# A change to a kernel

A Trainium2 kernel in raw Bass. Each change is traced through the code before it is run; then its result is given, and at the end why.

## The inputs

From the reference program:

~~~python
kernel_name = 'mk_macaron_d2_jaxref_r8_ffe9b1'
~~~

The reference program's inputs, by name, type and shape:

~~~text
L0_attn_x: float32 [4, 1024, 128]
L0_attn_W_in: float32 [128, 1056]
L0_attn_A_log: float32 [32]
L0_attn_dt_bias: float32 [32]
L0_attn_B_norm_bias: float32 [1, 64]
L0_attn_C_norm_bias: float32 [1, 64]
L0_attn_W_out: float32 [256, 128]
L0_ffn_Wg: float32 [128, 8]
L0_ffn_bg: float32 [8]
L0_ffn_W1: float32 [8, 128, 512]
L0_ffn_b1: float32 [8, 512]
L0_ffn_W2: float32 [8, 512, 128]
L0_ffn_b2: float32 [8, 128]
L1_attn_Wq: float32 [128, 128]
L1_attn_bq: float32 [128]
L1_attn_Wk: float32 [128, 128]
L1_attn_bk: float32 [128]
L1_attn_Wv: float32 [128, 128]
L1_attn_bv: float32 [128]
L1_attn_Wo: float32 [128, 128]
L1_attn_bo: float32 [128]
L1_ffn_base_w: float32 [128, 128]
L1_ffn_base_b: float32 [128]
L1_ffn_gate_w: float32 [10, 128]
L1_ffn_lora_A: float32 [8, 16, 128]
L1_ffn_lora_B: float32 [8, 128, 16]
~~~

## The kernel

This version passes the check below. Parts that the changes do not touch are left out, as marked.

~~~python
from contextlib import ExitStack
import numpy as np
import concourse.bass as bass
from concourse import mybir
ALU = mybir.AluOpType
ACT = mybir.ActivationFunctionType
F32 = mybir.dt.float32
F16 = mybir.dt.float16
I32 = mybir.dt.int32
AX_X = mybir.AxisListType.X
P = 128
D = 128
BATCHES, TIME = 4, 1024
TILES = BATCHES * TIME // P
BATCH_TILES = TIME // P
GROUP = 4
GROUPS = TILES // GROUP
# ... lines 18 to 21 left out
    def link(self, ins):
        ins.then_inc(self.sem, 1)
        self.n += 1
        self.eng.wait_ge(self.sem, self.base + self.n)
# ... lines 26 to 30 left out
class Core:
    def __init__(self, nc, ctx, x_in, consts):
# ... lines 33 to 37 left out
        self.rstd = ctx.enter_context(nc.sbuf_tensor("ln_rstd", [P, TILES], F32))
        self.tmp1 = ctx.enter_context(nc.sbuf_tensor("ln_tmp1", [P, TILES], F32))
        self.tmp2 = ctx.enter_context(nc.sbuf_tensor("ln_tmp2", [P, TILES], F32))
        self.minus_half = ctx.enter_context(nc.sbuf_tensor("minus_half", [P, 256], F32))
# ... lines 42 to 58 left out
    def sem(self, name):
        return self.ctx.enter_context(self.nc.semaphore(name))
# ... lines 61 to 80 left out
    def ln_stats(self, dve, chain, var_ready, rstd_ready):
# ... lines 82 to 97 left out
        rstd = self.rstd[:]
# ... lines 99 to 114 left out
    shape = [P, TILES, E]
# ... lines 116 to 130 left out
class ExpertRows:
    def __init__(self, core):
        nc, E, H = core.nc, Experts.E, Experts.H
# ... lines 134 to 139 left out
class Experts:
    E, H, HC = 8, 512, 4
    Y_SCALE = 4096.0
    TOP = 16384.0
    def __init__(self, core, ctx, a, consts, shared, layer):
        nc = core.nc
        self.consts, self.layer = consts, layer
        def sb(name, shape, dt=F32):
            return ctx.enter_context(nc.sbuf_tensor(f"experts{self.layer}_{name}", shape, dt))
        self.Wg, self.bg = a["L0_ffn_Wg"], a["L0_ffn_bg"]
        self.W1, self.b1, self.W2, self.b2 = a["L0_ffn_W1"], a["L0_ffn_b1"], a["L0_ffn_W2"], a["L0_ffn_b2"]
# ... lines 151 to 153 left out
        self.b2_all = sb("b2", [P, self.E, D])
# ... lines 155 to 174 left out
    def part(self, n):
# ... lines 176 to 189 left out
        self.core, nc = core, core.nc
# ... lines 191 to 225 left out
class Preparation:
    def __init__(self, core, ctx, w):
        self.core, self.w = core, w
        nc = self.nc = core.nc
        def sb(name, shape, dt=F32):
            return ctx.enter_context(nc.sbuf_tensor(f"prep_{name}", shape, dt))
# ... lines 232 to 246 left out
        self.scaled, self.high_ready, self.low_ready = sem("scaled"), sem("high_ready"), sem("low_ready")
# ... lines 248 to 255 left out
    def pool_ones(self, pool):
        g_ = self.nc.gpsimd
# ... lines 258 to 260 left out
    def pool_lows(self, pool):
        g_, w = self.nc.gpsimd, self.w
# ... lines 263 to 319 left out
def moe_ffn(core, tag, w, combine, after=None):
    core.next_stage()
    nc = core.nc
    v, s, t, g_ = nc.vector, nc.scalar, nc.tensor, nc.gpsimd
    E, HC = w.E, w.HC
# ... lines 325 to 330 left out
    with ExitStack() as ctx:
        def sb(name, shape, dt=F32):
            return ctx.enter_context(nc.sbuf_tensor(f"{tag}_{name}", shape, dt))
# ... lines 334 to 338 left out
        with ExitStack() as rctx:
            def rsb(name, shape, dt=F32):
                return rctx.enter_context(nc.sbuf_tensor(f"{tag}_{name}", shape, dt))
# ... lines 342 to 357 left out
            at = rsb("at", [P, 2, TILES])
# ... lines 359 to 371 left out
            dve_chain, var_ready, rstd_ready = sem("dve_chain"), sem("var_ready"), sem("rstd_ready")
            y_ready, y_turned, yT_ready, scored, logits_ready = (sem("y_ready"), sem("y_turned"), sem("yT_ready"),
# ... lines 374 to 380 left out
            with nc.Block() as block:
# ... lines 382 to 392 left out
                def _(sp):
# ... lines 394 to 401 left out
                    for q in range(4):
                        part = slice(q * TILES // 4, (q + 1) * TILES // 4)
# ... lines 404 to 410 left out
                def _(dve):
# ... lines 412 to 424 left out
                    def low_rows(g):
                        tiles = slice(g * GROUP, (g + 1) * GROUP)
# ... lines 427 to 429 left out
                    def take_logits(g):
                        tiles = slice(g * GROUP, (g + 1) * GROUP)
# ... lines 432 to 517 left out
                def _(pe):
                    def turn(g):
                        pe.wait_ge(y_ready, g + 1)
# ... lines 521 to 552 left out
                def _(act):
# ... lines 554 to 556 left out
                    s.activation(core.warm[:], core.minus_half[:, 0:1], ACT.Exp).then_inc(core.passed, 1)
                    if prep:
                        prep.act_bias(act)
                    for g in range(GROUPS):
                        act.wait_ge(y_ready, g + 1)
# ... lines 562 to 567 left out
                    s.activation(gap[:, 1], gap[:, 0], ACT.Exp).then_inc(exp_ready, 1)
                    if prep:
                        prep.act_scale(act)
        SC = w.scales
        with ExitStack() as ectx:
            def esb(name, shape, dt=F32):
                return ectx.enter_context(nc.sbuf_tensor(f"{tag}_{name}", shape, dt))
# ... lines 575 to 581 left out
            ps_o = ectx.enter_context(nc.psum_tensor(f"{tag}_ps_o", [P, 2, 512], F32))
# ... lines 583 to 591 left out
            with nc.Block() as block:
# ... lines 593 to 657 left out
                def _(act):
                    s.copy(ident16[:], core.ident[:]).then_inc(ident_ready, 1)
                    s.activation(core.warm[:], core.minus_half[:, 0:1], ACT.Gelu).then_inc(core.passed, 1)
# ... lines 661 to 666 left out
                    def gelu(i):
                        e = owners[i]
                        for c in range(HC):
# ... lines 670 to 673 left out
                            s.activation(hT[:, i % 2, c, :], ps_h[:, i % 2, c, :], ACT.Gelu,
                                         bias=w.b1T[:, bass.ds(e * HC + c, 1)], scale=SC[:, 6:7]).then_inc(h_ready, 1)
# ... lines 676 to 684 left out
                def _(dve):
                    owners = load_owners(dve)
                    def halves(i):
                        if i >= 2:
                            dve.wait_ge(out_done, i - 1)
                        for n in range(2):
                            part = slice(n * HC // 2, (n + 1) * HC // 2)
# ... lines 692 to 695 left out
                            v.scalar_tensor_tensor(h16[:, i % 2, 1, part], hT[:, i % 2, part], SC[:, 5:6],
                                                   h16[:, i % 2, 0, part], ALU.mult, ALU.subtract).then_inc(low_ready, 1)
# ... lines 698 to 722 left out
def interleave(streams):
    waiting = []
    def put(order, start, stream):
        at = next(stream, None)
        if at is not None:
            waiting.append((start + at, order, start, stream))
# ... lines 729 to 734 left out
class Uses:
    GAP = 0.1
    def __init__(self, banks, full, free, streams):
        self.banks, self.full, self.free, self.place, self.taken = banks, full, free, {}, 0
        self.streams = streams = {name: (start + 1e-4 * n, steps) for n, (name, (start, steps)) in enumerate(streams.items())}
        self.moves, self.move = {name: [] for name in streams}, {}
        read, at, moved = [0.0] * len(banks), {name: 0 for name in streams}, {name: 0.0 for name in streams}
# ... lines 742 to 757 left out
    def at(self, name, step):
        return self.streams[name][0] + step + max([0.0] + [move for write, move in self.moves[name] if write <= step])
    def moving(self, name, stream):
        for step in stream:
            yield self.at(name, step) if not isinstance(step, tuple) else self.streams[name][0] + step[0] + self.move[step[1]]
# ... lines 763 to 769 left out
    def written(self, ins, key):
        ins.then_inc(self.full[self.place[key] % len(self.banks)], 1)
    def wait(self, eng, key):
        n, b = divmod(self.place[key], len(self.banks))
        eng.wait_ge(self.full[b], n + 1)
        return self.banks[b]
    def read(self, ins, key):
        ins.then_inc(self.free[self.place[key] % len(self.banks)], 1)
# ... lines 778 to 789 left out
RMS_EPS = 1e-6
# ... lines 791 to 813 left out
def ssm(core, tag, a, consts, combine):
    core.next_stage()
    nc = core.nc
    NT, H, N, R, PD = BATCH_TILES, 32, 64, 2, 8
    DI = H * PD
    XR = DI * R
    K_X, K_V, SLOTS, RAW = 7, 5, 12, 288
    SCALE = float((N * R) ** -0.5)
    W_in, W_out = a["L0_attn_W_in"], a["L0_attn_W_out"]
    DP = W_in.shape[1]
    v, s_, t_, g_ = nc.vector, nc.scalar, nc.tensor, nc.gpsimd
    with ExitStack() as ctx:
        def sb(name, shape, dt=F32):
            return ctx.enter_context(nc.sbuf_tensor(f"{tag}_{name}", shape, dt))
# ... lines 828 to 831 left out
        sums = sb("sums", [P, 8, P])
        shift = sb("shift", [P, 2, P])
        masks = sb("masks", [P, 4, BLOCK])
        A_b = sb("A_b", [P, H])
        bias_b = sb("bias_b", [P, H])
        norm_b = sb("norm_b", [P, 3, N])
        y = sb("y", [P, GROUP, D])
        yT = sb("yT", [P, NT * P])
# ... lines 840 to 848 stand in the diff
        outp = sb("outp", [P, SLOTS, 8, H])
        xw = sb("xw", [P, SLOTS, K_X, H])
        X = sb("X", [P, 2, K_X, XR])
        near = sb("near", [P, 2, 4, R, BLOCK])
        far = sb("far", [P, 2, R, P - BLOCK])
        Y6 = sb("Y6", [P, 6, DI])
        ysum = sb("ysum", [P, DI])
        u = sb("u_out", [P, 2, DI])
        usq = sb("usq", [P, DI])
        uT = sb("uT", [P, 2, 2, P])
        uss = sb("uss", [P, 2])
        ums = sb("ums", [P, 2])
        urs = sb("urs", [P, 2])
        bct = sb("bct", [P, 2, 2, P])
        state = sb("state", [P, 2, DI])
        bank = ctx.enter_context(nc.psum_tensor(f"{tag}_ps", [P, 4, 512], F32))
# ... lines 865 to 872 stand in the diff
        def slots(g):
            return slice(g % 3 * GROUP, g % 3 * GROUP + GROUP)
        def before(g):
            return (g - 3) * GROUP + GROUP
        PERIOD, NORM = 12, 28
        FIRST = 99.5
        K = [FIRST + PERIOD * n for n in range(TILES)]
        C_AT = [K[b * NT] - (58 if b else 50) for b in range(BATCHES)]
        G_AT = [C_AT[g // 2] - (46 if g % 2 else 68 if g else 49.5) for g in range(GROUPS)]
# ... lines 882 to 895 left out
        uses = Uses([ring[:, i, :] for i in range(4)], [sem(f"full{i}") for i in range(4)], [sem(f"free{i}") for i in range(4)], streams)
        def moving(name, stream):
            return 0, uses.moving(name, stream)
        def tile_columns(j):
            return slice(j * P, (j + 1) * P)
        def wait_inputs(eng, n):
# ... lines 902 to 904 left out
            eng.wait_ge(S["w_ready"], g + 1)
        with nc.Block() as block:
            @block.sync
            def _(sp):
                for dst, src in ((win[:], W_in), (wout[:], W_out.rearrange("(i p) d -> p i d", p=P)),
# ... lines 910 to 915 left out
                    sp.dma_start(dst, src).then_inc(S["loaded"], 16)
            @block.tensor
            def _(pe):
                def project(g):
                    yield NORM + 6
                    pe.wait_ge(S["y_ready"], g + 1)
                    ps = uses.take(pe, ("g", g, "y"))
                    for j in range(GROUP):
                        ins = t_.transpose(ps[:, tile_columns(j)], y[:, j, :], core.ident[:])
                    uses.written(ins, ("g", g, "y"))
                    for j in range(GROUP):
                        yield NORM + 10 + 1.5 * j
                        uses.wait_read(pe, ("g", g, "y"))
                        pe.wait_ge(S["loaded"], LOADS)
                        ps = uses.take(pe, ("g", g, j))
                        uses.written(t_.matmul(ps[:, 0:RAW], yT[:, tile_columns(g % 2 * GROUP + j)], win[:, DI + XR:DP],
                                               start=True, stop=True), ("g", g, j))
# ... lines 933 to 941 left out
                def coefficients(b):
                    for n in range(4):
                        yield 13 + 1.3 * n
                        pe.wait_ge(S["coef_in"], b + 1)
# ... lines 946 to 953 left out
                    thm = flat(sm["thm"][:])
# ... lines 955 to 962 left out
                    vn = flat(sm["vn"][:])
# ... lines 964 to 966 left out
                def turn(n):
                    yield -18
                    pe.wait_ge(S["rot_ready"], n // GROUP + 1)
# ... lines 970 to 976 left out
                def dots(n):
                    yield -14
                    uses.wait_read(pe, ("t", n))
                    if n:
                        pe.wait_ge(S["near_ready"], n)
                        pe.wait_ge(S["far_ready"], n)
                    for r in range(R):
                        if r:
                            yield -13
                            pe.wait_ge(S["s_done"], 2 * n + 1)
# ... lines 987 to 993 left out
                        ins.then_inc(S["s_done"], 1)
# ... lines 995 to 1004 left out
                def near_level(n, o, k, x, r, start, stop):
                    for m in range(0, P, BLOCK):
                        rows = slice(m, m + BLOCK)
                        ins = t_.matmul(o[rows], near[rows, n % 2, k, r, :], weighed(n, x, r, rows), start=start, stop=stop,
                                        skip_group_check=True)
                    return ins
                def levels(n):
                    yield 0
                    pe.wait_ge(S["near_ready"], n + 1)
                    pe.wait_ge(S["far_ready"], n + 1)
# ... lines 1015 to 1021 stand in the diff
                            near_level(n, ps_o[0][:, 0:DI], k, k, r, k == 0 and r == 0, k == 1 and r == 1)
                    for r in range(R):
                        ins = near_level(n, ps_o[0][:, DI:], 2, 2, r, r == 0, r == 1)
# ... lines 1025 to 1031 stand in the diff
                            t_.matmul(ps_o[2][m + 32:m + 64, 0:DI], far[m:m + 32, n % 2, r, 0:32],
                                      weighed(n, 5, r, slice(m, m + 32)), start=(r == 0), stop=(r == 1), skip_group_check=True)
                    for r in range(R):
                        ins = t_.matmul(ps_o[1][64:128, DI:], far[0:64, n % 2, r, 32:96], weighed(n, 4, r, slice(0, 64)),
                                        start=(r == 0), stop=(r == 1), skip_group_check=True)
                    ins.then_inc(S["o_done"], 1)
                    pe.wait_ge(S["state_ready"], n + 1)
                    t_.matmul(ps_o[2][:, DI:], flat(bct[:, n % 2, 1:2, :]), state[:, n % 2, :], start=True, stop=True,
                              skip_group_check=True).then_inc(S["o_done"], 1)
# ... lines 1041 to 1060 left out
            def _(act):
                def project(g):
                    b, h = g // 2, g % 2
                    tiles = slice(h * GROUP, (h + 1) * GROUP)
                    yield NORM + 4
                    act.wait_ge(S["rstd"], 2 * g + 2)
                    if g:
                        uses.wait(act, ("g", g - 1, "y"))
                    for j in range(GROUP):
                        n = slice(g * GROUP + j, g * GROUP + j + 1)
                        ins = s_.activation(y[:, j, :], core.x[:, g * GROUP + j, :], ACT.Identity, bias=core.tmp1[:, n], scale=core.rstd[:, n])
                    ins.then_inc(S["y_ready"], 1)
                    yield NORM + 8, ("g", g, "y")
                    ps = uses.wait(act, ("g", g, "y"))
                    if g >= 2:
                        uses.wait(act, ("x", g - 2, 5))
                    uses.read(s_.copy(yT[:, h * GROUP * P:(h + 1) * GROUP * P], ps), ("g", g, "y"))
                    for j in range(GROUP):
                        yield NORM + 12 + 1.5 * j, ("g", g, j)
                        ps = uses.wait(act, ("g", g, j))
# ... lines 1081 to 1092 stand in the diff
                        yield 1.3 * n + 2, ("x", g, k)
                        ps = uses.wait(act, ("x", g, k))
                        if g >= 3:
                            act.wait_ge(S["u_ready"], before(g))
                        if k < 4:
                            ins = s_.activation(zx[:, base + k, 0:512], ps, ACT.Silu)
                        else:
                            two = slice(base + 2 * (k - 4), base + 2 * (k - 4) + 2)
                            ins = s_.activation(zx[:, two, 512:768], ps.rearrange("p (t c) -> p t c", t=2), ACT.Silu)
                        uses.read(ins, ("x", g, k))
                def coefficients(b):
                    yield 1.6
                    act.wait_ge(S["dt_in_ready"], b + 1)
                    s_.activation(sm["e"][:], sm["u"][:], ACT.Exp).then_inc(S["dt_exp"], 1)
                    if b == 0:
                        act.wait_ge(S["loaded"], LOADS)
                        s_.activation(A_b[:], A_b[:], ACT.Exp).then_inc(S["A_ready"], 1)
                    act.wait_ge(S["lam_in_ready"], b + 1)
                    s_.activation(sm["el"][:], sm["lam"][:], ACT.Exp, scale=-1.0).then_inc(S["lam_exp"], 1)
# ... lines 1112 to 1129 stand in the diff
                            for j in range(3):
                                bc = raw[:, t, j * N:(j + 1) * N]
                                ins = s_.mul(bc, bc, rs[:, t * 3 + j:t * 3 + j + 1])
                        ins.then_inc(S["bc_scaled"], 1)
                    yield 24.4
                    act.wait_ge(S["r_ready"], b + 1)
                    s_.activation(sm["sin"][:], sm["ang"][:], ACT.Sin).then_inc(S["sin_ready"], 1)
                    s_.activation(sm["cos"][:], sm["ang"][:], ACT.Sin, scale=0.5).then_inc(S["sin_ready"], 1)
                    act.wait_ge(S["sin_ready"], 4 * b + 2)
                    s_.activation(sm["cos"][:], sm["cos"][:], ACT.Square).then_inc(S["sin_ready"], 1)
                    act.wait_ge(S["sin_ready"], 4 * b + 3)
                    s_.activation(sm["cos"][:], sm["cos"][:], ACT.Copy, bias=1.0, scale=-2.0).then_inc(S["sin_ready"], 1)
                def copy_turned(n):
                    yield -16, ("t", n)
                    ps = uses.wait(act, ("t", n))
                    if n >= 2:
                        act.wait_ge(S["o_done"], 3 * (n - 1))
                    uses.read(s_.copy(bct[:, n % 2].rearrange("p j t -> p (j t)"), ps[:, 0:2 * P]), ("t", n))
                def far_levels(n):
                    yield -10.8
                    act.wait_ge(S["near_ready"], n + 1)
                    if n >= 2:
                        act.wait_ge(S["o_done"], 3 * (n - 1))
                    s_.copy(far[0:96, n % 2], ps_s[0:96, n % 2, :, BLOCK:]).then_inc(S["far_ready"], 1)
                def square(n):
# ... lines 1155 to 1160 left out
                    s_.activation(usq[:], u[:, n % 2, :], ACT.Square, accum_out=uss[:, n % 2:n % 2 + 1]).then_inc(S["uss_ready"], 1)
# ... lines 1162 to 1172 left out
            def _(pool):
# ... lines 1174 to 1178 left out
                def norm(g):
# ... lines 1180 to 1184 left out
                    g_.tensor_tensor(half, even, odd, ALU.subtract).then_inc(chain.sem, 1)
                    g_.tensor_tensor(mean, even, odd, ALU.add).then_inc(chain.sem, 1)
                    chain.n += 2
                    chain.link(g_.tensor_tensor(var, core.stats[:, ts, 2], core.stats[:, ts, 5], ALU.add))
                    chain.link(g_.tensor_tensor(half, half, half, ALU.mult))
                    g_.tensor_scalar(mean, mean, -0.5, None, ALU.mult).then_inc(chain.sem, 1)
                    g_.tensor_scalar(half, half, 0.25, None, ALU.mult).then_inc(chain.sem, 1)
                    chain.n += 2
                    chain.link(g_.tensor_scalar(var, var, 1.0 / D, LN_EPS, ALU.mult, ALU.add))
                    chain.link(g_.tensor_tensor(var, var, half, ALU.add))
                    g_.tensor_tensor(core.rstd[:, ts], var, core.minus_half[:, 0:GROUP], ALU.pow).then_inc(S["rstd"], 1)
                    pool.wait_ge(S["rstd"], 2 * g + 1)
# ... lines 1197 to 1204 stand in the diff
                    if n >= 2:
                        pool.wait_ge(S["o_done"], 3 * (n - 1))
                    q, shape = n % SLOTS, [P, K_X - K_V, H, 16]
                    g_.tensor_tensor(X[:, n % 2, K_V:].rearrange("p k (h d) -> p k h d", h=H),
                                     zx[:, q, 256:768].rearrange("p (h d) -> p h d", h=H).unsqueeze(1).broadcast_to(shape),
                                     xw[:, q, K_V:].unsqueeze(3).broadcast_to(shape), ALU.mult).then_inc(S["x2_ready"], 1)
                def sum_up(n):
                    yield 9.8
# ... lines 1213 to 1216 left out
                    g_.tensor_tensor(u[:, n % 2, :], ysum[:], zx[:, n % SLOTS, 0:256], ALU.mult).then_inc(S["u_ready"], 1)
                def inverse_rms(n):
# ... lines 1219 to 1221 left out
                    g_.tensor_scalar(ums[:, m], uss[:, m], 1.0 / DI, RMS_EPS, ALU.mult, ALU.add).then_inc(S["ums_ready"], 1)
# ... lines 1223 to 1225 left out
                    g_.tensor_tensor(urs[:, m], ums[:, m], core.minus_half[:, 0:1], ALU.pow).then_inc(S["urs_ready"], 1)
                interleave([(K[n], weigh(n)) for n in range(TILES)] + [(K[n], sum_up(n)) for n in range(TILES)] +
                           [(K[n], inverse_rms(n)) for n in range(TILES)] + [(G_AT[g], fetch(g)) for g in range(GROUPS)] +
                           [(G_AT[g], norm(g)) for g in range(GROUPS)] + [(C_AT[b], coefficients(b)) for b in range(BATCHES)])
                core.clear(pool)
            @block.vector
            def _(dve):
                chain = Chain(dve, S["dve_chain"])
                T3 = [P, NT, H]
                c = {n: x[:] for n, x in sm.items()}
                bc3 = raw[:, :, 0:3 * N].rearrange("p t (j n) -> p t j n", j=3)
                def take(g):
# ... lines 1238 to 1249 stand in the diff
                        for j in range(GROUP):
                            uses.wait_read(dve, ("g", g, j))
                    dve.wait_ge(S["loaded"], LOADS)
# ... lines 1253 to 1261 stand in the diff
                        chain.link(v.tensor_scalar(A_b[:], A_b[:], -1.0, None, ALU.mult))
# ... lines 1263 to 1282 stand in the diff
                        dve.wait_ge(S["bc_scaled"], 2 * b + h + 1)
                        chain.link(v.tensor_tensor(raw[:, tiles, 0:3 * N], raw[:, tiles, 0:3 * N], norm_b[:].rearrange("p j n -> p (j n)")
                                                   .unsqueeze(1).broadcast_to([P, GROUP, 3 * N]), ALU.mult))
                    yield 20.9, ("c", b, "ang")
                    ps = uses.wait(dve, ("c", b, "ang"))
                    chain.link(v.tensor_scalar(flat(c["turn"]), ps[:, 0:256], 1.0 / TWO_PI, ROUND_MAGIC, ALU.mult, ALU.add))
                    chain.link(v.tensor_scalar(c["turn"], c["turn"], ROUND_MAGIC, None, ALU.subtract))
                    yield 22.5, ("c", b, "ang")
# ... lines 1291 to 1294 left out
                    v.tensor_scalar(c["ang"], c["ang"], PI_F32, -PI_F32, ALU.min, ALU.max).then_inc(S["r_ready"], 1)
                    for h in range(2):
                        g = 2 * b + h
                        tiles = slice(h * GROUP, (h + 1) * GROUP)
                        yield 25 + 3 * h, ("c", b, "vn")
                        ps = uses.wait(dve, ("c", b, "vn"))
                        vn = ps[:, h * P:(h + 1) * P].rearrange("p (t h) -> p t h", t=GROUP)
                        dve.wait_ge(S["leafx_ready"], g + 1)
                        uses.wait_read(dve, ("c", b, h))
                        uses.wait_read(dve, ("c", b, 2 + h))
                        if g >= 3:
                            dve.wait_ge(S["x_ready"], before(g))
                            dve.wait_ge(S["x2_ready"], before(g))
# ... lines 1308 to 1311 left out
                        ins = v.tensor_tensor(c["w"][:, tiles], c["g"][:, tiles], vn, ALU.add)
                        if h:
                            uses.read(ins, ("c", b, "vn"))
                            uses.wait_read(dve, ("c", b, "vn"))
                        else:
                            chain.link(ins)
                        chain.link(v.tensor_tensor(w[:, :, 2:6, :], outp[:, slots(g), 1:5, :], c["w"][:, tiles].unsqueeze(2)
                                                   .broadcast_to([P, GROUP, 4, H]), ALU.mult))
# ... lines 1320 to 1347 stand in the diff
                    if n >= 2:
                        dve.wait_ge(S["o_done"], 3 * (n - 1))
                    shape = [P, 4, R, BLOCK]
                    v.tensor_tensor(near[:, n % 2], ps_s[:, n % 2, :, 0:BLOCK].unsqueeze(1).broadcast_to(shape),
                                    masks[:].unsqueeze(2).broadcast_to(shape), ALU.mult).then_inc(S["near_ready"], 1)
                def weigh(n):
                    yield -15.5
                    wait_inputs(dve, n)
                    if n >= 2:
                        dve.wait_ge(S["o_done"], 3 * (n - 1))
# ... lines 1358 to 1361 left out
                def states(n):
                    i, now, then = n % NT, state[:, n % 2, :], state[:, (n + 1) % 2, :]
                    if i == 0:
                        yield -3
                        if n >= 2:
                            dve.wait_ge(S["o_done"], 3 * (n - 1))
# ... lines 1368 to 1370 left out
                    if i:
                        yield 0.5
                        dve.wait_ge(S["o_done"], 3 * n)
# ... lines 1374 to 1376 left out
                    yield 2.6, ("st", n)
                    ps = uses.wait(dve, ("st", n))
                    if i:
                        uses.read(v.tensor_tensor(then, then, ps[:, 0:DI], ALU.add), ("st", n))
                    else:
                        if n:
                            dve.wait_ge(S["o_done"], 3 * n)
                        uses.read(v.tensor_copy(then, ps[:, 0:DI]), ("st", n))
# ... lines 1385 to 1403 stand in the diff
                    v.tensor_tensor(ysum[:], Y6[:, 0], Y6[:, 1], ALU.add).then_inc(S["summed_up"], 1)
                def finish(n):
                    yield 23.5, ("r", n)
                    ps = uses.wait(dve, ("r", n))
                    dve.wait_ge(S["urs_ready"], n + 1)
                    xt = core.x[:, n, :]
                    uses.read(v.scalar_tensor_tensor(xt, ps[:, 0:D], urs[:, n % 2:n % 2 + 1], xt, ALU.mult, ALU.add), ("r", n))
# ... lines 1411 to 1413 left out
                for i in range(3):
                    v.memset(ps_o[i], 0.0).then_inc(S["dve_chain"], 1)
                v.memset(bank[:, 3, :], 0.0).then_inc(S["dve_chain"], 1)
                chain.n += 4
                dve.wait_ge(chain.sem, chain.n)
                dve.sem_inc(S["zeroed"], 1)
                interleave([(K[n], scale(n)) for n in range(TILES)] +
# ... lines 1421 to 1427 stand in the diff
    def __init__(self):
        H = TIME // 2
        low = [[(0, 0, H, 0)], [(1, P, H - P, 0), (3, 3 * P, P, H - P)], [(2, 2 * P, 2 * P, 0)]]
        high = [[(kb, H, H, 0)] for kb in range(4)] + [[(kb + 4, q0 + H, width, at) for kb, q0, width, at in piece] for piece in low]
        self.pieces = (low, high)
        self.works, self.flushes, self.last_work, self.steps = [], {}, {}, GROUPS * 4
        for s in range(self.steps):
# ... lines 1435 to 1471 left out
class LastWeights:
    LOADS = 16 * 15
    def __init__(self, core, ctx, a, consts):
        nc, self.a, self.consts = core.nc, a, consts
        def sb(name, shape):
            return ctx.enter_context(nc.sbuf_tensor(f"last_{name}", shape, F32))
# ... lines 1478 to 1484 left out
        self.bias = sb("bias", [P, 4 * D])
        self.order = sb("order", [P, self.E])
        self.tri = sb("tri", [P, P])
        self.loaded = core.sem("last_loaded")
# ... lines 1489 to 1491 left out
    def load(self, sp):
        a, rows = self.a, self.rows
        for n, x in enumerate("qkvo"):
            sp.dma_start(rows[:, n, :], a[f"L1_attn_W{x}"]).then_inc(self.loaded, 16)
            sp.dma_start(self.bias[:, n * D:(n + 1) * D], a[f"L1_attn_b{x}"].unsqueeze(0).broadcast_to([P, D])).then_inc(self.loaded, 16)
        for dst, src in ((rows[:, 4, :], a["L1_ffn_base_w"]), (rows[:, 5, :], a["L1_ffn_lora_A"].rearrange("e r d -> (e r) d")),
# ... lines 1498 to 1501 left out
            sp.dma_start(dst, src).then_inc(self.loaded, 16)
def layer1(core, tag, a, out, weights, combine):
    core.next_stage()
    nc = core.nc
    NH, DK, HG, SPLIT = 16, 8, 4, 4
    SCALE = float(1.0 / np.sqrt(DK * 2.0) / 1.5)
    UNIT = 64.0
    VW, VP = DK + 1, 32
    H = TIME // 2
    ET, RANK, _ = a["L1_ffn_lora_A"].shape
    E = a["L1_ffn_gate_w"].shape[0]
    PSLOTS = 14
    v, s_, t_, g_ = nc.vector, nc.scalar, nc.tensor, nc.gpsimd
    cut = Scores()
    NW = len(cut.works)
    with ExitStack() as ctx:
        def sb(name, shape, dt=F32):
            return ctx.enter_context(nc.sbuf_tensor(f"{tag}_{name}", shape, dt))
# ... lines 1520 to 1522 left out
        wcat, lB, wqkv, wo, base_b, bias, order, tri = (weights.wcat, weights.lB, weights.wqkv, weights.wo, weights.base_b,
# ... lines 1524 to 1533 left out
        ss, rn, rt = (sb(n, [P, GROUP * 2 * NH]) for n in ("ss", "rn", "rt"))
# ... lines 1535 to 1543 left out
        bank = ctx.enter_context(nc.psum_tensor(f"{tag}_ps", [P, 5, 512], F32))
        bank2 = ctx.enter_context(nc.psum_tensor(f"{tag}_ps2", [P, 3, 512], F32))
        ps_s = [bank[:, 0:2, :], bank[:, 2:4, :]]
        ps_o = bank[:, 4, :]
# ... lines 1548 to 1550 left out
        S = {n: sem(n) for n in names}
# ... lines 1552 to 1570 left out
        uses = Uses([bank2[:, i, :] for i in range(3)], [sem(f"full{i}") for i in range(3)], [sem(f"free{i}") for i in range(3)], streams)
        with nc.Block() as block:
            @block.tensor
            def _(pe):
# ... lines 1575 to 1618 left out
                def scores():
                    for w, (s, visits) in enumerate(cut.works):
# ... lines 1621 to 1633 left out
                        ins.then_inc(S["s_done"], 1)
# ... lines 1635 to 1661 left out
                def project(g):
                    yield 1
                    pe.wait_ge(S["o_done"], 4 * g + 4)
                    turn(("e", g, "o"), O[:, g % 2])
                    yield 5
                    uses.wait_read(pe, ("e", g, "o"))
                    multiply(("e", g, "out"), oT, wo[:], D)
                def turn_weights():
                    pe.wait_ge(weights.loaded, weights.LOADS)
# ... lines 1671 to 1685 left out
            def _(act):
                def lora(i, g):
# ... lines 1688 to 1704 left out
                    s_.activation(flat(left[i][:]), flat(left[i][:]), ACT.Exp).then_inc(S[f"exp{i}"], 1)
                def heads(g):
# ... lines 1707 to 1713 left out
                    if g:
                        act.wait_ge(S["ss_ready"], g)
                    s_.activation(sq[:], qk[:, g % 2], ACT.Square).then_inc(S["squared"], 1)
                    yield 19
                    act.wait_ge(S["ss_ready"], g + 1)
                    if g:
                        act.wait_ge(S["qn_ready"], g)
                    s_.activation(rn[:], ss[:], ACT.Ln).then_inc(S["act_chain"], 1)
                    act.wait_ge(S["act_chain"], g + 1)
                    s_.activation(rn[:], rn[:], ACT.Exp, scale=-0.5).then_inc(S["norm_ready"], 1)
                    for j in range(GROUP):
                        yield 33.8 + 1.2 * j, ("p", g, j)
                        b, at = g // 2, (g % 2 * GROUP + j) * P
# ... lines 1727 to 1729 left out
                def exps():
                    for w, (s, visits) in enumerate(cut.works):
                        yield BEGIN + w
                        act.wait_ge(S["s_done"], w + 1)
                        if w >= PSLOTS:
                            before, read = cut.works[w - PSLOTS]
                            act.wait_ge(S["pv_done"], cut.flushes[before, read[-1][0]])
                        for i, n, width in cut.runs[w]:
                            s_.activation(probs[:, w % PSLOTS, i:i + n, 0:width], ps_s[w % 2][:, i:i + n, 0:width], ACT.Exp,
                                          scale=SCALE / (UNIT * UNIT)).then_inc(S["e_done"], 1)
                def project(g):
                    yield 3, ("e", g, "o")
                    ps = uses.wait(act, ("e", g, "o"))
                    if g:
                        uses.wait(act, ("e", g - 1, "out"))
                    uses.read(s_.copy(oT[:], ps), ("e", g, "o"))
# ... lines 1746 to 1758 left out
            def _(pool):
                chain = Chain(pool, S["pool_chain"])
                def norm(i, g):
# ... lines 1762 to 1769 left out
                    g_.tensor_tensor(half, even, odd, ALU.subtract).then_inc(chain.sem, 1)
                    g_.tensor_tensor(mean, even, odd, ALU.add).then_inc(chain.sem, 1)
# ... lines 1772 to 1774 left out
                    g_.tensor_scalar(mean, mean, 0.5, None, ALU.mult).then_inc(chain.sem, 1)
                    g_.tensor_scalar(half, half, 0.25, None, ALU.mult).then_inc(chain.sem, 1)
# ... lines 1777 to 1779 left out
                    g_.tensor_tensor(core.rstd[:, ts], var, core.minus_half[:, 0:GROUP], ALU.pow).then_inc(S[f"rstd{i}"], 1)
                def heads(g):
# ... lines 1782 to 1786 left out
                    for n in range(2):
                        qn = qk[:, g % 2].rearrange("p j (n h d) -> p j n h d", n=2, d=DK)[:, :, n]
                        for m in range(2):
                            g_.tensor_copy(split[:, :, n, :, m if n == 0 else 2 * m, :], qn).then_inc(S["hi_ready"], 1)
# ... lines 1791 to 1812 left out
            def _(dve):
# ... lines 1814 to 1917 left out
                    v.tensor_scalar(ss[:], ss[:], 1e-16, None, ALU.max).then_inc(S["ss_ready"], 1)
# ... lines 1919 to 1964 left out
                        dve.sem_inc(S["o_done"], 1)
                def project(g):
                    xg = core.x[:, group(g), :]
                    yield 6.8, ("e", g, "out")
                    ps = uses.wait(dve, ("e", g, "out"))
                    uses.read(v.scalar_tensor_tensor(xg, ps.rearrange("p (j d) -> p j d", j=GROUP), 0.5, xg, ALU.mult, ALU.add), ("e", g, "out"))
                    uses.wait_read(dve, ("e", g, "out"))
                    chain.link(v.tensor_tensor(xg, xg, bias[:, 3 * D:4 * D].unsqueeze(1).broadcast_to([P, GROUP, D]), ALU.add))
                    count(2, g)
# ... lines 1974 to 1993 left out
        core = Core(nc, ctx, a["L0_attn_x"], consts)
# ... lines 1995 to 2033 left out
~~~

## The check

Each version is built for the chip and then run in the instruction-level simulator with its race detector on. The run must end, and the outputs must be finite and agree with the reference within bounds. A version can fail by a data race, a semaphore race, a deadlock, NaN or inf, wrong values, a read of memory that it has not written, or a refusal by the build. The simulator fills memory that was never written with NaN and refuses most reads of bytes that still belong to an earlier tile.

## Change 1, to the kernel above

~~~diff
--- before.py
+++ after.py
@@ -840,9 +840,10 @@
         zx = sb("zx", [P, SLOTS, DI + XR])
         raw = sb("raw", [P, NT, RAW])
         rot = sb("rot", [P, SLOTS, 3, N])
-        scratch = sb("scratch", [P, GROUP * 3 * N])
+        part = [sb(f"part{i}", [P, GROUP, 3, N]) for i in range(2)]
         sm = {n: sb(n, [P, NT, H]) for n in ("u", "e", "dt", "lam", "g", "vn", "w", "ld", "ldf", "thm", "ang",
                                              "turn", "sin", "cos", "leafx", "el")}
+        squares = sb("squares", [P, 3, N])
         dtm = sb("dtm", [P, NT])
         ss = sb("ss", [P, NT * 3])
         rs = sb("rs", [P, NT * 3])
@@ -865,8 +866,8 @@
         ring = ctx.enter_context(nc.psum_tensor(f"{tag}_ring", [P, 4, 512], F32))
         ps_o = [bank[:, i, :] for i in range(3)]
         ps_s = bank[:, 3, :].rearrange("p (s r l) -> p s r l", s=2, r=R)
-        names = ("loaded dve_chain pool_chain rstd y_ready A_ready zeroed squared summed dt_in_ready dt_exp lam_in_ready lam_exp "
-                 "ln_done ss_ready rs_ready bc_scaled coef_in leafx_ready r_ready sin_ready w_ready rot_ready s_done near_ready far_ready "
+        names = ("loaded dve_chain pool_chain rstd y_ready A_ready zeroed summed dt_in_ready dt_exp lam_in_ready lam_exp el_done "
+                 "ln_done lam_done rs_ready bc_scaled coef_in leafx_ready r_ready sin_ready w_ready rot_ready s_done near_ready far_ready "
                  "x_ready x2_ready o_done scaled halved summed_up state_ready u_ready uss_ready ums_ready urs_ready added").split()
         S = {n: sem(n) for n in names}
         LOADS = 160
@@ -1015,7 +1016,7 @@
                     pe.wait_ge(S["x_ready"], n + 1)
                     pe.wait_ge(S["x2_ready"], n + 1)
                     if n:
-                        pe.wait_ge(S["scaled"], 3 * n - 2)
+                        pe.wait_ge(S["scaled"], 2 * n - 1)
                     pe.wait_ge(S["zeroed"], 1)
                     for k in range(2):
                         for r in range(R):
@@ -1025,7 +1026,7 @@
                     ins.then_inc(S["o_done"], 1)
                     yield 3
                     if n:
-                        pe.wait_ge(S["scaled"], 3 * n)
+                        pe.wait_ge(S["scaled"], 2 * n)
                     for r in range(R):
                         near_level(n, ps_o[1][:, 0:DI], 3, 3, r, r == 0, r == 1)
                         for m in (0, 64):
@@ -1081,12 +1082,18 @@
                         if b:
                             act.wait_ge(S["rot_ready"], 2 * b)
                         uses.read(s_.copy(raw[:, h * GROUP + j, :], ps[:, 0:RAW]), ("g", g, j))
-                    yield NORM + 19
                     for j in range(GROUP):
+                        yield NORM + 18 + 1.2 * j
                         uses.wait_read(act, ("g", g, j))
-                    if g:
-                        act.wait_ge(S["summed"], g)
-                    s_.activation(scratch[:].rearrange("p (t c) -> p t c", t=GROUP), raw[:, tiles, 0:3 * N], ACT.Square).then_inc(S["squared"], 1)
+                        if b:
+                            act.wait_ge(S["rs_ready"], 2 * b)
+                        if g or j:
+                            act.wait_ge(S["summed"], 4 * g + j)
+                        for n in range(3):
+                            at = (h * GROUP + j) * 3 + n
+                            ins = s_.activation(squares[:, n, :], raw[:, h * GROUP + j, n * N:(n + 1) * N], ACT.Square,
+                                                accum_out=ss[:, at:at + 1])
+                        ins.then_inc(S["summed"], 1)
                 def widen(g):
                     base = slots(g).start
                     for n, k in enumerate((0, 1, 4, 2, 3, 5)):
@@ -1112,18 +1119,22 @@
                     yield 2.4
                     act.wait_ge(S["dt_exp"], b + 1)
                     s_.activation(sm["u"][:], sm["e"][:], ACT.Ln, bias=1.0).then_inc(S["ln_done"], 1)
+                    act.wait_ge(S["lam_exp"], b + 1)
+                    s_.activation(sm["el"][:], sm["el"][:], ACT.Ln, bias=1.0).then_inc(S["el_done"], 1)
+                    act.wait_ge(S["el_done"], b + 1)
+                    s_.activation(sm["lam"][:], sm["el"][:], ACT.Exp, scale=-1.0).then_inc(S["lam_done"], 1)
                     for n in range(4):
                         yield 16.5 + 1.3 * n, ("c", b, n)
                         g, k0 = 2 * b + n % 2, n // 2 * 4
                         ps = uses.wait(act, ("c", b, n))
                         if g >= 3:
-                            act.wait_ge(S["scaled"], 3 * before(g))
+                            act.wait_ge(S["scaled"], 2 * before(g))
                         if k0 == 0:
                             s_.activation(flat(sm["leafx"][:, n * GROUP:(n + 1) * GROUP]), ps[:, 0:P], ACT.Exp,
                                           scale=-1.0).then_inc(S["leafx_ready"], 1)
                         uses.read(s_.activation(outp[:, slots(g), k0:k0 + 4].rearrange("p t k h -> p k t h"),
                                                 ps.rearrange("p (k t h) -> p k t h", k=4, t=GROUP), ACT.Exp), ("c", b, n))
-                    act.wait_ge(S["rs_ready"], b + 1)
+                    act.wait_ge(S["rs_ready"], 2 * b + 2)
                     for h in range(2):
                         yield 20.8 + 1.6 * h
                         for t in range(h * GROUP, (h + 1) * GROUP):
@@ -1197,8 +1208,12 @@
                     g_.tensor_tensor(half, mean, core.rstd[:, ts], ALU.mult).then_inc(S["rstd"], 1)
                 def coefficients(b):
                     yield 7
-                    pool.wait_ge(S["ss_ready"], b + 1)
-                    g_.tensor_tensor(rs[:], ss[:], core.minus_half[:, 0:NT * 3], ALU.pow).then_inc(S["rs_ready"], 1)
+                    pool.wait_ge(S["summed"], 8 * (b + 1))
+                    if b:
+                        pool.wait_ge(S["bc_scaled"], 2 * b)
+                    g_.tensor_scalar(rs[:], ss[:], 1.0 / N, RMS_EPS, ALU.mult, ALU.add).then_inc(S["rs_ready"], 1)
+                    pool.wait_ge(S["rs_ready"], 2 * b + 1)
+                    g_.tensor_tensor(rs[:], rs[:], core.minus_half[:, 0:NT * 3], ALU.pow).then_inc(S["rs_ready"], 1)
                 def weigh(n):
                     yield -13
                     wait_inputs(pool, n)
@@ -1238,12 +1253,6 @@
                     for j in range(GROUP):
                         yield 2.6 * j + 6.9 * g + 8 if g < 2 else 5 * j + 11
                         combine.add(dve, g * GROUP + j)
-                def project(g):
-                    h = g % 2
-                    yield NORM + 22.5
-                    dve.wait_ge(S["squared"], g + 1)
-                    v.tensor_reduce(ss[:, h * 12:h * 12 + 12], scratch[:].rearrange("p (t n) -> p t n", n=N), AX_X,
-                                    ALU.add).then_inc(S["summed"], 1)
                 def coefficients(b):
                     yield 0.5
                     for g in (2 * b, 2 * b + 1):
@@ -1253,9 +1262,6 @@
                     chain.link(v.tensor_tensor(c["u"], raw[:, :, 192:224], bias_b[:].unsqueeze(1).broadcast_to(T3), ALU.add))
                     v.tensor_scalar(c["u"], c["u"], 30.0, None, ALU.min).then_inc(S["dt_in_ready"], 1)
                     v.tensor_scalar(c["lam"], raw[:, :, 224:256], -80.0, None, ALU.max).then_inc(S["lam_in_ready"], 1)
-                    yield 6.2
-                    dve.wait_ge(S["summed"], 2 * b + 2)
-                    v.tensor_scalar(ss[:], ss[:], 1.0 / N, RMS_EPS, ALU.mult, ALU.add).then_inc(S["ss_ready"], 1)
                     yield 6.6
                     if b == 0:
                         dve.wait_ge(S["A_ready"], 1)
@@ -1263,20 +1269,16 @@
                         chain.link(v.tensor_scalar(norm_b[:, 2, :], norm_b[:, 2, :], SCALE, None, ALU.mult))
                     dve.wait_ge(S["ln_done"], b + 1)
                     chain.link(v.tensor_scalar(c["dt"], c["u"], 0.5, 0.0001, ALU.min, ALU.max))
-                    dve.wait_ge(S["lam_exp"], b + 1)
-                    chain.link(v.tensor_scalar(c["el"], c["el"], 1.0, None, ALU.add))
-                    chain.link(v.reciprocal(c["lam"], c["el"]))
                     chain.link(v.tensor_tensor(c["ld"], c["dt"], A_b[:].unsqueeze(1).broadcast_to(T3), ALU.mult))
                     yield 8
                     chain.link(v.tensor_scalar(c["ldf"], c["ld"], LEAF_FLOOR, None, ALU.max))
+                    chain.link(v.tensor_reduce(dtm[:], c["dt"], AX_X, ALU.add))
+                    chain.link(v.scalar_tensor_tensor(c["thm"], raw[:, :, 256:288], 1.0 / H, dtm[:].unsqueeze(2).broadcast_to(T3),
+                                                      ALU.mult, ALU.mult))
+                    yield 9.5
+                    dve.wait_ge(S["lam_done"], b + 1)
                     chain.link(v.tensor_tensor(c["g"], c["lam"], c["dt"], ALU.mult))
-                    chain.link(v.tensor_scalar(c["lam"], c["lam"], -1.0, 1.0, ALU.mult, ALU.add))
-                    chain.link(v.tensor_tensor(c["vn"], c["lam"], c["dt"], ALU.mult))
-                    yield 9.5
-                    chain.link(v.tensor_reduce(dtm[:], c["dt"], AX_X, ALU.add))
-                    chain.link(v.tensor_scalar(dtm[:], dtm[:], 1.0 / H, None, ALU.mult))
-                    v.tensor_tensor(c["thm"], raw[:, :, 256:288], dtm[:].unsqueeze(2).broadcast_to(T3),
-                                    ALU.mult).then_inc(S["coef_in"], 1)
+                    v.tensor_tensor(c["vn"], c["dt"], c["g"], ALU.subtract).then_inc(S["coef_in"], 1)
                     for h in range(2):
                         tiles = slice(h * GROUP, (h + 1) * GROUP)
                         yield 26.6 + 2.4 * h
@@ -1320,28 +1322,27 @@
                         v.tensor_tensor(w[:, :, 6, :], outp[:, slots(g), 6, :], c["w"][:, tiles], ALU.mult).then_inc(S["w_ready"], 1)
                     yield 29.5
                     dve.wait_ge(S["sin_ready"], 4 * b + 4)
-                    part = [scratch[:, i * 384:(i + 1) * 384].rearrange("p (t j n) -> p t j n", t=GROUP, j=3) for i in range(2)]
                     for h in range(2):
                         g = 2 * b + h
-                        tiles, shape = slice(h * GROUP, (h + 1) * GROUP), [P, GROUP, 3, N // 2]
-                        cosb = c["cos"][:, tiles].unsqueeze(2).broadcast_to(shape)
-                        sinb = c["sin"][:, tiles].unsqueeze(2).broadcast_to(shape)
-                        b1, b2 = bc3[:, tiles, :, 0:N // 2], bc3[:, tiles, :, N // 2:N]
-                        for i, (p, q, op) in enumerate(((b1, b2, ALU.add), (b2, b1, ALU.subtract))):
-                            yield 30.5 + 3.4 * h + 1.7 * i
-                            chain.link(v.tensor_tensor(part[0], p, cosb, ALU.mult))
-                            chain.link(v.tensor_tensor(part[1], q, sinb, ALU.mult))
-                            if g >= 3 and i == 0:
-                                last = before(g) - 1
-                                uses.wait(dve, ("t", last))
-                                if last % NT < NT - 1:
-                                    uses.wait(dve, ("st", last))
-                            ins = v.tensor_tensor(rot[:, slots(g), :, i * (N // 2):(i + 1) * (N // 2)], part[0], part[1], op)
+                        tiles = slice(h * GROUP, (h + 1) * GROUP)
+                        pairs, shape = raw[:, tiles, 0:3 * N].rearrange("p t (k n) -> p t k n", n=N // 2), [P, GROUP, 6, N // 2]
+                        yield 30.5 + 3.4 * h
+                        for i, name in enumerate(("cos", "sin")):
+                            chain.link(v.tensor_tensor(part[i][:].rearrange("p t j (k n) -> p t (j k) n", k=2), pairs,
+                                                       c[name][:, tiles].unsqueeze(2).broadcast_to(shape), ALU.mult))
                             if i == 0:
-                                chain.link(ins)
-                            else:
-                                ins.then_inc(S["rot_ready"], 1)
-                                dve.wait_ge(S["rot_ready"], g + 1)
+                                yield 31.5 + 3.4 * h
+                        if g >= 3:
+                            last = before(g) - 1
+                            uses.wait(dve, ("t", last))
+                            if last % NT < NT - 1:
+                                uses.wait(dve, ("st", last))
+                        one, two = slice(0, N // 2), slice(N // 2, N)
+                        yield 32.5 + 3.4 * h
+                        chain.link(v.tensor_tensor(rot[:, slots(g), :, one], part[0][:, :, :, one], part[1][:, :, :, two], ALU.add))
+                        v.tensor_tensor(rot[:, slots(g), :, two], part[0][:, :, :, two], part[1][:, :, :, one],
+                                        ALU.subtract).then_inc(S["rot_ready"], 1)
+                        dve.wait_ge(S["rot_ready"], g + 1)
                 def near_levels(n):
                     yield -12
                     dve.wait_ge(S["s_done"], 2 * n + 2)
@@ -1385,19 +1386,20 @@
                     uses.wait_read(dve, ("st", n))
                     dve.sem_inc(S["state_ready"], 1)
                 def scale(n):
-                    for i in range(3):
-                        yield (4.3, 6.2, 7.2)[i]
-                        dve.wait_ge(S["o_done"], 3 * n + i + 1)
+                    for i, banks in enumerate((slice(0, 1), slice(1, 3))):
+                        yield (4.3, 7)[i]
+                        dve.wait_ge(S["o_done"], 3 * n + (1, 3)[i])
                         if n:
                             dve.wait_ge(S["summed_up"], n)
-                        v.tensor_tensor(Y6[:, 2 * i:2 * i + 2].rearrange("p k (h d) -> p (k h) d", h=H),
-                                        ps_o[i].rearrange("p (q d) -> p q d", d=PD),
-                                        outp[:, n % SLOTS, 2 * i:2 * i + 2, :].rearrange("p k h -> p (k h)").unsqueeze(2)
-                                        .broadcast_to([P, 2 * H, PD]), ALU.mult).then_inc(S["scaled"], 1)
-                        if i:
-                            dve.wait_ge(S["scaled"], 3 * n + i + 1)
-                            dve.wait_ge(S["halved"], 2 * n + i - 1)
-                            v.tensor_tensor(Y6[:, 0:2], Y6[:, 0:2], Y6[:, 2 * i:2 * i + 2], ALU.add).then_inc(S["halved"], 1)
+                        k = slice(2 * banks.start, 2 * banks.stop)
+                        v.tensor_tensor(Y6[:, k].rearrange("p k (h d) -> p (k h) d", h=H),
+                                        bank[:, banks, :].rearrange("p b (q d) -> p (b q) d", d=PD),
+                                        outp[:, n % SLOTS, k, :].rearrange("p k h -> p (k h)").unsqueeze(2)
+                                        .broadcast_to([P, (k.stop - k.start) * H, PD]), ALU.mult).then_inc(S["scaled"], 1)
+                    for i in (1, 2):
+                        dve.wait_ge(S["scaled"], 2 * n + 2)
+                        dve.wait_ge(S["halved"], 2 * n + i - 1)
+                        v.tensor_tensor(Y6[:, 0:2], Y6[:, 0:2], Y6[:, 2 * i:2 * i + 2], ALU.add).then_inc(S["halved"], 1)
                     dve.wait_ge(S["halved"], 2 * n + 2)
                     if n:
                         dve.wait_ge(S["u_ready"], n)
@@ -1421,7 +1423,6 @@
                            [moving(("st", n), states(n)) if n % NT < NT - 1 else (K[n], states(n)) for n in range(TILES)] +
                            [(K[n], near_levels(n)) for n in range(TILES)] + [(K[n], weigh(n)) for n in range(TILES)] +
                            [moving(("r", n), finish(n)) for n in range(TILES)] + [(G_AT[g], take(g)) for g in range(GROUPS)] +
-                           [moving(("g", g), project(g)) for g in range(GROUPS)] +
                            [moving(("c", b), coefficients(b)) for b in range(BATCHES)])
 class Scores:
     CAPS = (2, 2)
~~~

### Trace

1. Hunks in order.
   - Buffers: `scratch` [P,768] goes; `part0`, `part1` [P,4,3,64] and `squares` [P,3,64] come.
   - Names: `squared`, `ss_ready` go; `el_done`, `lam_done` come.
   - PE: `scaled` waits become 2n-1 and 2n.
   - ACT `project`: squares with `accum_out` into `ss`, `summed` once per tile.
   - ACT `coefficients`: Ln and Exp give `lam`; `scaled` 2*before(g); `rs_ready` 2b+2.
   - Pool: `rs` by two ops.
   - DVE: `project` and the `ss` scaling removed; `lam`, `thm`, `vn` reworked; rotation through `part`; `scale` in two ops; one stream entry removed.

2. Space. Before: scratch 3072 bytes. After: 2×3072 + 768 = 6912 bytes, growth 3840 bytes per partition. Some of the other allocations are left out, so no total can be formed. The growth is small.

3. Semaphore counts of `scaled`. Two increments per n. `scale(n)` i=0 gives 2n+1 and reads bank 0 after `o_done` 3n+1; i=1 gives 2n+2 and reads banks 1 and 2 after `o_done` 3n+3. PE before writing `ps_o[0]` for tile n waits 2n-1: n=1 gives 1, the bank 0 read of tile 0. Before `ps_o[1]`, 2n: n=1 gives 2, both banks read. The last tile, n=31, needs 61 and 62 of at most 64. Can 2n-1 be met otherwise? Only DVE increments it, each time on a compute instruction, and these complete in order, so no.

4. Does PE reach `o_done` 3n+3 without DVE's second `scaled`? The third increment needs `state_ready` n+1. That comes from `states(n)`, or from the end of the previous one. For the previous tile, `states` at 2.6 ends with `dve.sem_inc(S["state_ready"], 1)` and prepares then = n+1. For i=0, -3 sets state. `states(n)` at 0.5 waits `o_done` 3n: the previous tile. DVE's `scale(n)` at 4.3 then 7 stands behind `states(n)` at 2.6. The PE's third matmul of n is at about 3, state_ready n+1 was given earlier. No cycle between them. The old wait for `o_done` 3n+3 was at 7.2, so 7 barely moves it. PE stream items up to that matmul wait `scaled` 2n, from the previous period at 7, in time.

5. Bank legality. `bank[:, 1:3, :]` rearranged `p b (q d) -> p (b q) d`: b stride 512, q stride 8, 64 q; 64×8=512, so (b q) merges into 128 steps of 8. The out is Y6[:, 2:6], 4×256 = 1024 elements, as (k h) = 128, d 8. `outp` slice k 2:6 gives 128 columns broadcast by 8. Shapes agree. Only one input is in PSUM. Another engine's access to banks 1, 2 at once: PE writes of n+1 wait 2n+2. Bank 0 likewise by 2n+1. It crosses a bank on a DVE read; the Trainium skill's advanced details say trn2 allows reading several PSUM banks by one instruction.

6. Y6 hazards. `Y6` write of tile n waits `summed_up` n: tile n-1's read of Y6[0:2] is done, and `halved` ordered it after the adds. `halved` adds: i=1 waits `scaled` 2n+2 and `halved` 2n; i=2 waits 2n+1. Then `dve.wait_ge(S["halved"], 2 * n + 2)`. Is Y6[0:2], from `scaled` 2n+1, complete at value 2n+2? Two increments are needed, so yes. Closed.

7. `outp` reuse: ACT waits `scaled` 2*before(g). before(3)=4 gives 8: tiles 0 to 3 done. g=7: before 20, 40. Slots of g are g%3, used before by g-3, whose tiles end at before(g). Right.

8. `squares`. ACT: first g=0, j=0 no wait; j=1 waits `summed` 1; j=0 of g=1 waits 4. The increment rides on the third activation of each tile only. The three write separate columns, and the ACT queue is in order, so the third's completion covers the first two under the passing pattern: y activations also increment on `ins` alone. The `accum_out` target `ss[:, at:at+1]`: at runs (h*4+j)*3+n, 0 to 23, matching [P, NT*3] and the reduction's layout h*12 + t*3 + n. Is accumulation started fresh per activation? `usq` with `accum_out=uss` is used per tile with no memset shown, then fed to the rms, so it overwrites. `N` is 64 and the inner variable n only shadows nothing used afterward; `tiles` and `base` are unaffected. Does `ps` matter? No.

9. Raw hazards. The squares read raw[:, h*4+j, ...] after `uses.wait_read(act, ("g", g, j))`, copy complete. `ss` WAR for b>0: `act.wait_ge(S["rs_ready"], 2 * b)`: Pool read of ss in b-1 gives 2(b-1)+1, covered by 2b. Does `rs_ready` 2b happen before? Pool coefficients(b-1) precede. `uses.wait_read` was used by `scratch` before in the same way; `NORM + 18 + 1.2*j` is 46 to 49.6, against copies at 40 to 44.5.

10. Schedule. G_AT[0] = C_AT[0]-49.5; last square at 49.6 → C+0.1. g=1: C_AT-46+49.6 = C+3.6. Pool waits `summed` 8(b+1) at C+7. For even g ≥2: C-68+49.6. ACT `rs_ready` 2b wait at G_AT[2b]+46 = C_AT[b]-22; C_AT[1] = K[8]-58 = 137.5+... K[8]=195.5, so 137.5, while C_AT[0] = 49.5. Pool's rs at C_AT[0]+7 is 56.5, long before 115.5. Later C steps are 96. Squares of g=2b+1 start at C+0, after ACT's C+1.6 items interleave; ACT at C+1.6 waits `dt_in_ready`. DVE gives it at 0.5 after the raw copies (C-46+44.5=C-1.5) plus moves. If "g" moves later, does ACT's square wait anything of the DVE? No, only `rs_ready`, `summed` and the `uses.wait_read` of ACT's own copy. The yields without a key in a moving stream use `at`, which is monotone in step.

11. ACT order with `rs_ready` 2b+2 from C+20.4 on, Pool at C+7 with `summed` by C+3.6 plus moves. Moves of ("g",g) could push the square past C+7, and past ACT's own `rs_ready` wait it would cycle; DVE's `coefficients` waits for the same raw reads, and ACT's 1.6 wait on that DVE step already binds the copies. Small shift only. Pool: `bc_scaled` 2b for b>0: ACT finished reading `rs` of b-1. Two increments per b, from `2 * b + h + 1`. Good. `rs` then waits 2b+1 before pow. Pow reads up to 24 columns of `minus_half` of 256.

12. `rs_ready` as an ambiguous count: Pool alone increments, each awaited or in order. At value 2b the wait means both of b-1. Good.

13. `el` chain. ACT: Exp(-lam) into `el`, `lam_exp` b+1; wait; Ln(el+1) in place, `el_done`; wait; Exp(-·) into `lam`: 1/(1+e^-lam), the sigmoid. For lam at -80: e^80 = 5.5e34, finite. Accurate enough? ScalarE table error is small. Lam large: el tiny, ln 0, result 1. Write of `lam` by ACT: the Exp of `lam` read is complete at `lam_exp`. Next batch: DVE writes c["lam"] at b+1 step 0.5; prior readers are DVE's `g` op, chained. `el` of b+1 overwritten by ACT after `lam_in_ready`; its last reader is ACT's own, awaited through `lam_done`, which DVE waited. `u` likewise: Ln at `dt_exp`.

14. `vn`. Old: (1-lam)*dt. New: dt - g with g=lam*dt. Equal. `coef_in` rides on `vn`; thm completed through the chain before. PE reads `thm`, `vn`, `ldf` after `coef_in`: `thm` and `ldf` are chained, and `vn` carries it. `thm`: raw*(1/H)*dtm; H=32, dtm the sum over h. Operand `dtm[:].unsqueeze(2).broadcast_to(T3)` has shape [P,8,32]. Good. After that, `c["lam"]`'s former value 1-lam: who else reads it? The left-out lines 1308 to 1311 stand inside an h-loop around `c["g"]`, `vn`, `leafx`; they are unseen. `reads of c["el"]`: none shown.

15. `bc_scaled`/raw WAR: the `thm` read of raw columns 256:288 occurs before; ACT rewriting raw waits `rot_ready` 2b, after it. The squares' read of raw 0:192 against ACT's `s_.mul(bc, bc, rs)`: same engine, ordered by `rs_ready` through `summed`. DVE's raw writes follow `bc_scaled`.

16. Rotation. raw[:, tiles, 0:192] as (k n), n=32, k=6: j-major halves. `part[i]` [P,4,3,64] `p t j (k n) -> p t (j k) n` with k=2: 6 groups of 32. `c["cos"][:, tiles]` [P,4,32] unsqueezed to [P,4,6,32]. Good. Then rot one = b1 cos + b2 sin; part0 one, part1 two. rot two = b2 cos - b1 sin. Both match the old. The chain makes both parts complete before. The first rot add is chained, the second signals `rot_ready` and is awaited; next h overwrites `part` after it. Slot waits precede both rot writes for g>=3. The name `part` is shadowed? Elsewhere in `ssm` no other `part` is printed; sb names `part0`, `part1` collide with nothing visible.

17. Moving the waits for ("t", last) and ("st", last) from 30.5 to 31.5+3.4h: later than before for the same g, then held by rot at 32.5. b=1, h=1, g=3: last=3; K[3]=135.5, C_AT[1]+34.9=172.4. Fine. g=4: last 7, K[7]=183.5, t near 165.5+, C_AT[2]=K[16]-58=233.5. Fine. First use of rot: tile 8b turn at K-18 = C+40 against 32.5+3.4 = 35.9; b=0: K-18=C+32 for g=0, rot of h=0 at C+32.5. PE queue is apart from DVE: PE's turn(0) waits while DVE's h=0 at 32.5 must not stand behind something needing turn(0). DVE `weigh(0)` at K-15.5 = C+34.5 and `near_levels(0)` at C+38, waiting `s_done` 2. g=1's rot at C+35.9 is before C+38. `near_levels(0)` needs dots(0), needs turn(0), needs `rot_ready` 1: given at 32.5. No cycle. The b=0 `w_ready` is given ahead of the step at 29.5, so before.

18. Weighing. The highest remaining risks are the missing 1308 lines and moves on ("c", b), which are unseen. The riskiest new access is the two-bank PSUM read, closed by `dve.wait_ge(S["o_done"], 3 * n + (1, 3)[i])` and PE's `scaled` 2n. Next is `ss` rewritten by ACT, closed by `rs_ready` 2b. Forecast: the version passes.

Verdict before the run: it passes the check (chance of passing: 80 in 100).

### Result

The version deadlocked.

~~~text
DeadlockException: Deadlock detected!
simulate(): machine quiescent with 47 timeline(s) still parked — deadlock:
  core 0 I-11543: parked on SemWait { wait: SyncWait { sync_type: semaphore, id: 182, ant_name: Some("ssm_summed"), wait_mode: sem_ge_imm, wait_value: Some(4), wait_reg: None }, receive_overhead_ns: 8 }
  core 0 I-12672: parked on SemWait { wait: SyncWait { sync_type: semaphore, id: 182, ant_name: Some("ssm_summed"), wait_mode: sem_ge_imm, wait_value: Some(8), wait_reg: None }, receive_overhead_ns: 35 }
  core 0 I-13465: parked on SemWait { wait: SyncWait { sync_type: semaphore, id: 180, ant_name: Some("ssm_A_ready"), wait_mode: sem_ge_imm, wait_value: Some(1), wait_reg: None }, receive_overhead_ns: 7 }
  core 0 I-15117: parked on SemWait { wait: SyncWait { sync_type: semaphore, id: 97, ant_name: Some("barrier_Pool_Activation_PE_DVE_SP_release"), wait_mode: sem_ge_imm, wait_value: Some(1), wait_reg: None }, receive_overhead_ns: 0 }
[cut]
~~~

## Trying a fix

The cut message shows a wait for `ssm_summed` 4, one for 8 and one for `ssm_A_ready` 1. The wait for 4 is ACT's, in `project(1)` at j = 0: `4 * g + j`. `interleave` emits ACT's code by time. `G_AT[0]` is C-49.5 and `G_AT[1]` is C-46, with C = `C_AT[0]`. The squares stand at 46 + 1.2j, so group 0 has them at C-3.5, C-2.3, C-1.1 and C+0.1, but group 1 starts at C+0. ACT therefore waits for the fourth increment before the activations that give it. Only three arrive; Pool's wait for `8 * (b + 1)` and DVE's for `A_ready`, which ACT gives later, follow. The changed line `act.wait_ge(S["summed"], 4 * g + j)` assumes group order. The wait must count the increments already emitted on ACT. Shorter spacing would still depend on the moves of each stream.

~~~diff
--- before.py
+++ after.py
@@ -1061,4 +1061,5 @@
             @block.scalar
             def _(act):
+                issued = []
                 def project(g):
                     b, h = g // 2, g % 2
@@ -1088,6 +1089,6 @@
                         if b:
                             act.wait_ge(S["rs_ready"], 2 * b)
-                        if g or j:
-                            act.wait_ge(S["summed"], 4 * g + j)
+                        if issued:
+                            act.wait_ge(S["summed"], len(issued))
                         for n in range(3):
                             at = (h * GROUP + j) * 3 + n
@@ -1095,4 +1096,5 @@
                                                 accum_out=ss[:, at:at + 1])
                         ins.then_inc(S["summed"], 1)
+                        issued.append((g, j))
                 def widen(g):
                     base = slots(g).start
~~~

Each square now waits on `summed` exactly for the squares emitted before it, in whatever order the streams interleave, so by this wait ACT cannot wait for its own later work and `squares` stays guarded. Groups 0 and 1 still give eight increments in all, and batch 1 starts far later, so Pool's total of 8 covers the whole `ss`. No buffer or semaphore is added. What remains is a second fault hidden by this one: the reworked `lam`, the two-bank scale or the rotation beside left-out lines. Chance of passing: 80 in 100.

The patched version passed the check.

The run confirms the count taken on ACT and the eight increments that Pool awaits; the patched version was not run on a chip. It cures the fault and gives up nothing of the change: each tile's squares still wait for the ones issued before them, as the shared `squares` needs. Pool's `8 * (b + 1)` counts one batch at a time, since ACT's wait for `rs_ready` holds the next batch's squares until Pool has passed its own wait. The order of the batches on ACT still rests on the times: squares of the next batch issued before the last ones of this batch would wait there for ever.

## Why change 1 failed

The rule that decides is queue order: a wait on an engine's queue blocks every later instruction of it. The Trainium skill's page on PSUM calls the ScalarE queue strict FIFO, so a chip would hang as well (not run).

Before the change ACT had one square per group, and its wait `act.wait_ge(S["summed"], g)` was met from another queue, by DVE's `tensor_reduce`. The order of two groups' squares on ACT was fixed by one time each, 47 after each `G_AT`, so they could not interleave by the printed times.

The trace in hindsight. Step 10 failed. It wrote "last square at 49.6 → C+0.1" and later "Squares of g=2b+1 start at C+0", but never set the two beside each other. The same step put the odd squares "after ACT's C+1.6 items", but C+0 and C+1.2 lie before C+1.6. Step 8 recorded "j=0 of g=1 waits 4" and assumed that groups are issued one after another. Step 11 looked for a cycle through Pool and DVE and missed one inside ACT.

`G_AT`, `NORM` and the yield line are printed and are enough to raise the alarm; the moves, most of the body of `interleave` and ACT's call of it are left out, and the message confirms the order. For later pairs the even squares end at C-18.4, so by these times only the first pair overlaps. Step 18 ranked the two-bank PSUM read as the riskiest access and did not rank the serial wait. The growth of 3840 bytes in step 2 and the `scaled` counts in step 3 hold.

To carry over. When time-placed streams on one engine share a counter whose waits assume a serial order, compute the absolute times of the last items of one stream and the first items of the next, above all for the pair whose start offsets differ from the rest.
